# A change to a kernel

A Trainium2 kernel in raw Bass. Each change is traced through the code before it is run; then its result is given, and at the end why.

## The inputs

The reference program's inputs, by name, type and shape:

~~~text
L0_attn_x: float32 [2, 512, 256]
L0_attn_in_proj_w: float32 [10272, 256]
L0_attn_conv_w: float32 [6144, 1, 4]
L0_attn_conv_b: float32 [6144]
L0_attn_dt_bias: float32 [32]
L0_attn_A_log: float32 [32]
L0_attn_D: float32 [32]
L0_attn_norm_w: float32 [4096]
L0_attn_out_proj_w: float32 [256, 4096]
L0_ffn_expert_bias: float32 [8]
L0_ffn_gate_w: float32 [8, 256]
L0_ffn_w1: float32 [8, 128, 256]
L0_ffn_w2: float32 [8, 256, 128]
L0_ffn_w3: float32 [8, 128, 256]
L0_ffn_sw1: float32 [128, 256]
L0_ffn_sw2: float32 [256, 128]
L0_ffn_sw3: float32 [128, 256]
L0_c: float32 [2, 256]
L0_wmod: float32 [256, 1536]
L1_attn_Wq: float32 [128, 256]
L1_attn_Wk: float32 [128, 256]
L1_attn_Wv: float32 [256, 256]
L1_attn_Wo: float32 [256, 256]
L1_ffn_w_shared1: float32 [256, 176]
L1_ffn_w_shared2: float32 [176, 256]
L1_ffn_w1: float32 [8, 256, 176]
L1_ffn_w2: float32 [8, 176, 256]
L1_ffn_w_router: float32 [256, 8]
L1_c: float32 [2, 256]
L1_wmod: float32 [256, 1536]
~~~

## The kernel

This version passes the check below. Parts that the changes do not touch are left out, as marked.

~~~python
from contextlib import ExitStack
import concourse.bass as bass
from concourse import mybir
B, S, D = 2, 512, 256
T = B * S
P = 128
KT = D // P
NT = T // P
TB = S // P
H = 32
G = 8
NG = 8
HG = H // NG
LN_EPS = 1e-5
RMS_EPS = 1e-6
E = 8
E1 = E + 1
HID1 = 176
FT = (E1, -(-E1 * HID1 // P))
# ... lines 20 to 24 left out
N = B * H
FIRST = 4
ORDER = [HG * k + m for k in list(range(0, NG, 2)) + list(range(1, NG, 2)) for m in range(HG)]
NEG = -3.0e38
CST = 3 * P + H + E * E + QG + 2 * K
C_STACK = 3 * P
C_LOWER = C_STACK + H
C_BLOCK = C_LOWER + E * E
C_IOTA = C_BLOCK + QG
# ... lines 34 to 40 stand in the diff
    with ctx:
        def sb(name, shape, dt=fp32):
            return ctx.enter_context(nc.sbuf_tensor(name, shape, dt))
        def sem(name):
            return ctx.enter_context(nc.semaphore(name))
        bank = [ctx.enter_context(nc.psum_tensor(f"bank{n}", [P, 512], fp32)) for n in range(8)]
        x_sb = sb("x_sb", [P, NT, D])
        acc = sb("acc", [P, NT, D])
        xT = sb("xT", [P, 4, S])
        hT = xT[:, :, :].rearrange("p (k c) s -> p k (c s)", k=KT)
        hTs = sb("hTs", [P, 2, KT, T], bf16)
        cst = sb("cst", [P, CST])
        ident, tri, ones = cst[:, 0:P], cst[:, P:2 * P], cst[:, 2 * P:3 * P]
        identb = sb("identb", [P, P], bf16)
        cT = sb("cT", [P, 2 * KT * B])
        sc = sb("sc", [P, 2 * KT * B])
        mods = sb("mods", [P, 2, 4, KT, B])
        gm = sb("gm", [P, 2, 2, B, D])
        small = sb("small", [P, 2 * H + E])
# ... lines 60 to 65 left out
        router = sb("router", [P, 2, KT, E])
# ... lines 67 to 69 left out
        def sb(name, shape, dt=fp32):
            return scan.enter_context(nc.sbuf_tensor(name, shape, dt))
# ... lines 72 to 81 left out
        BT = sb("BT", [P, S])
        ug = sb("ug", [P, 2, S])
# ... lines 84 to 107 stand in the diff
        ysq = sb("ysq", [P, S])
        sqa = sb("sqa", [P, 2, S])
        ssv = sb("ssv", [P, TB])
        rg = sb("rg", [P, TB])
# ... lines 112 to 118 left out
        def sb(name, shape, dt=fp32):
            return later.enter_context(nc.sbuf_tensor(name, shape, dt))
        sel = sb("sel", [PIECES * E1, sum(FT) * P], bf16)
        F1 = max(FT)
        w13 = sb("w13", [P, F1, 512])
# ... lines 124 to 135 stand in the diff
        cbT = sb("cbT", [PIECES * E1, T], bf16)
        r1 = sb("r1", [P, NT])
# ... lines 138 to 140 left out
        fth = sb("fth", [P, 2, S])
        fg = sb("fg", [P, S])
# ... lines 143 to 150 stand in the diff
        wqk = sb("wqk", [P, 2, KT, P])
        wv = sb("wv", [P, KT, D])
        wo = sb("wo", [P, KT, D])
# ... lines 154 to 189 left out
        names = ("d_cst d_x d_c d_wm0 d_wm1 d_small d_wbc d_out "
                 "modp_done gmod_done sc_done mods_done gm_done thc_done scb_done "
                 "dve_seq pool_seq act_seq xh_done tr_done hT_done hts_done "
                 "dtp_done dtz_done dta_done dcs_done dex_done cs_done csT_p csr_done d_csd e_dt "
                 "bcp_done wbs_hi wbs_done idb_done "
                 "c_proj c_raw c_step c_th c_bc c_mm c_evac c_cbm d_chn "
# ... lines 196 to 203 stand in the diff
                 "a_code a_cT a_cTc a_oh a_gat a_vw a_iota a_vwt a_oc a_oT a_mask "
                 " a_Q a_tb a_arg a_E a_PV a_O5 a_qT a_qm a_att a_attT a_attc a_out a_x").split()
        q = {n: sem(n) for n in names}
        d_wA = [sem(f"d_wA{n}") for n in range(4)]
# ... lines 208 to 213 stand in the diff
        ROOT = 12
        def rsqrt_steps(dve, out, v, tmp, step, first):
            n = first
            nc.vector.tensor_scalar(tmp[0].bitcast(i32), v.bitcast(i32), 1, None,
                                    ALU.logical_shift_right).then_inc(step, 1)
            dve.wait_ge(step, n + 1)
# ... lines 220 to 242 left out
        def _(sp):
# ... lines 244 to 254 left out
            def load_slot(s):
# ... lines 256 to 263 left out
                if s % HG == HG - 1 and (h3 := head(s - 3)):
# ... lines 265 to 268 left out
                    sp.dma_start(wB[:, k % 2], io["wob"][hid:hid + HG].rearrange("h p d -> p h d")).then_inc(d_wB[k % 2], 16)
            sp.wait_ge(q["csr_done"], 1)
            for b in range(B):
                sp.dma_start(csd[b].rearrange("h (t n) -> (h t) n", n=P), csr[:, b * P:(b + 1) * P]).then_inc(q["d_csd"], 16)
            sp.wait_ge(q["d_csd"], 16 * B)
            for s in range(N + 3):
                load_slot(s)
# ... lines 276 to 294 stand in the diff
                return store()
            sp.dma_start(wqk[:], io["wqk"]).then_inc(q["d_attn"], 16)
            sp.dma_start(wv[:], io["wv"]).then_inc(q["d_attn"], 16)
            sp.dma_start(wo[:], io["wo"]).then_inc(q["d_attn"], 16)
            for pc, ready in enumerate(("a_q0", "a_q2", "a_qp")):
                sp.wait_ge(q[ready], 1)
# ... lines 301 to 310 left out
        def _(pe):
# ... lines 312 to 323 left out
            def gates():
                for L in range(2):
                    w = (wm, wm1)[L]
                    for n, m in enumerate((2, 5)):
                        for b in range(B):
                            o = (L * 2 + n) * B + b
                            for kt in range(KT):
                                last = nc.tensor.matmul(
                                    bank[o // 2][:, (o % 2) * D:(o % 2 + 1) * D],
                                    scb[:, (L * KT + kt) * B + b, :], w[:, kt, m * D:(m + 1) * D],
                                    start=kt == 0, stop=kt == KT - 1)
# ... lines 335 to 349 stand in the diff
            pe.wait_ge(q["d_small"], 64)
            for t in range(NT):
                for kt in range(KT):
# ... lines 353 to 401 left out
            def group_slot(s):
# ... lines 403 to 416 left out
                    turn_keys(bank[7])
                if r == 3:
# ... lines 419 to 424 stand in the diff
                    n, b, hid = h0
                    w = (wAh[:, n % 4, :], wAl[:, n % 2, :])
# ... lines 427 to 429 left out
                    else:
                        pe.wait_ge(q["cv_step"], 3 * n)
                    split_product(bank[0][:, :], lambda a, kt: w[a][:, kt * P:(kt + 1) * P],
                                  lambda a, kt: hTs[:, a, kt, b * S:(b + 1) * S]).then_inc(q["px"], 1)
                if e and e[0] == 0:
                    k = e[1]
# ... lines 436 to 445 stand in the diff
                    if n:
                        pe.wait_ge(q["xdt_done"], n)
# ... lines 448 to 453 left out
                if h2:
# ... lines 455 to 461 left out
                    last.then_inc(q["py"], 1)
                if e:
                    t, k = e
                    if t == 0:
                        pe.wait_ge(q["wo_done"], HG * (k + 1))
# ... lines 467 to 476 stand in the diff
                    pe.wait_ge(q["M_done"], n + 1)
                    if n:
                        pe.wait_ge(q["yc_done"], n)
# ... lines 480 to 495 left out
                if h0:
# ... lines 497 to 499 left out
                    split_product(bank[1][:, :], lambda a, kt: w[a][:, (KT + kt) * P:(KT + kt + 1) * P],
                                  lambda a, kt: hTs[:, a, kt, b * S:(b + 1) * S]).then_inc(q["pg"], 1)
            pe.wait_ge(q["wbs_done"], 1)
            pe.wait_ge(q["hts_done"], 4)
            pe.wait_ge(q["gm_done"], 4)
            first_rows(0)
            first_rows(1)
            for gq in range(FIRST):
# ... lines 508 to 528 stand in the diff
                    f, b, par = m % nf, m // nf, m % 2
                    n = number(f, b)
                    if n > 1:
                        pe.wait_ge(q["fa_done"], n - 1)
                    pe.wait_ge(q["fw_done"], (FT[0] if L else 0) + f + 1)
# ... lines 534 to 542 left out
                def rows_out(m):
                    f, b = m % nf, m // nf
                    pe.wait_ge(q["w2_done"], (FT[0] if L else 0) + f + 1)
                    pe.wait_ge(q["fhs_done"], number(f, b) + 1)
                    for t in range(TB):
                        for a, c in ((0, 0), (0, 1), (1, 0)):
                            last = nc.tensor.matmul(bank[6 + t // 2][:, (t % 2) * D:(t % 2 + 1) * D],
# ... lines 550 to 573 stand in the diff
                        for o in (6, 7):
# ... lines 575 to 581 stand in the diff
            def heads():
                transposed_rows(2)
                pe.wait_ge(q["d_attn"], 48)
                for b in range(B):
                    pe.wait_ge(q["hT_done"], 8 + KT * (b + 1))
# ... lines 587 to 594 left out
                def tokens_first(b):
# ... lines 596 to 610 left out
                    cT_ = bank[2][:, :].bitcast(bf16)
# ... lines 612 to 700 left out
            pe.wait_ge(q["a_x"], B)
            experts(1)
        @block.scalar
# ... lines 704 to 717 stand in the diff
            act.wait_ge(q["dtz_done"], 2)
            nc.scalar.activation(dtmp[:, 1], dtmp[:, 1], ACT.Exp).then_inc(q["act_seq"], 1)
            act.wait_ge(q["act_seq"], 1)
            nc.scalar.activation(dtmp[:, 1], dtmp[:, 1], ACT.Ln, bias=1.0).then_inc(q["act_seq"], 1)
            nc.scalar.activation(small[:, H:2 * H], small[:, H:2 * H], ACT.Exp).then_inc(q["act_seq"], 1)
# ... lines 723 to 725 left out
            def group_taps(gq, m, pa):
                last = nc.scalar.activation(ub(gq, m), pa, ACT.Identity, scale=bcp[:, gq % G, m, 3:4],
                                            bias=bcp[:, gq % G, m, 4:5])
# ... lines 729 to 778 left out
            def scan_slot(s):
# ... lines 780 to 803 left out
                if h0:
# ... lines 805 to 809 left out
                    for t in range(TB):
                        last = nc.scalar.activation(rel[:, t * P:(t + 1) * P], csb[:, n % 2, t * P:(t + 1) * P], ACT.Relu,
                                                    scale=-1.0, bias=cs[:, b * TB + t, hid:hid + 1])
# ... lines 813 to 845 left out
                first_evac(gq - 1)
# ... lines 847 to 873 stand in the diff
                for f in range(nf):
                    nc.scalar.activation(w2s[:, 0, f, :], w2[:, f, :], ACT.Copy).then_inc(q["w2_hi"], 1)
                def hidden(m):
# ... lines 877 to 882 left out
                    if L == 0:
                        nc.scalar.activation(sS[:, par, :], bank[3 * par + 2][:, :], ACT.Copy).then_inc(q["fs_c"], 1)
# ... lines 885 to 887 left out
                    else:
                        nc.scalar.activation(fth[:, par, :], bank[3 * par][:, :], ACT.Tanh, scale=0.5)\
# ... lines 890 to 895 stand in the diff
            def heads():
                modulate(2, 1)
# ... lines 898 to 904 left out
                def pieces(b, between):
                    for side in range(2):
# ... lines 907 to 909 left out
                        nc.scalar.activation(kd[:, side, :], ks[:, b, :], ACT.Identity,
                                             bias=ext[:, b, side:side + 1]).then_inc(q["a_kd"], 1)
# ... lines 912 to 939 left out
                def turned(b):
# ... lines 941 to 945 left out
                for b in range(B):
                    def part(i, n):
# ... lines 948 to 993 left out
        def _(dve):
            count = [0]
            def link(ins):
                count[0] += 1
                ins.then_inc(q["dve_seq"], 1)
                dve.wait_ge(q["dve_seq"], count[0])
# ... lines 1000 to 1006 left out
            def row_stats(b0, b1):
                for t in range(b0 * TB, b1 * TB):
                    last = nc.vector.bn_stats(stats[:, t, :], x_sb[:, t, :])
                link(last)
                for t in range(b0 * TB, b1 * TB):
                    last = nc.vector.bn_aggr(mv[:, t, :], stats[:, t, :])
                link(last)
                part = slice(b0 * TB, b1 * TB)
                link(nc.vector.tensor_scalar(nwt[:, 2, part], mv[:, part, 1], LN_EPS, None, ALU.add))
            def row_roots(b0, b1):
                part = slice(b0 * TB, b1 * TB)
                rsqrt_steps(dve, rstd[:, part], nwt[:, 2, part], (nwt[:, 0, part], nwt[:, 1, part]), q["dve_seq"],
                            count[0])
                count[0] += NWT
            def normal_rows(b0, b1):
                for b in range(b0, b1):
                    for t in range(b * TB, (b + 1) * TB):
                        last = nc.vector.tensor_scalar(acc[:, t, :], x_sb[:, t, :], mv[:, t, 0:1], rstd[:, t:t + 1],
                                                       ALU.subtract, ALU.mult)
                    last.then_inc(q["xh_done"], 1)
            def normalise(b0, b1):
# ... lines 1028 to 1041 stand in the diff
                for m in (1, 3):
                    last = nc.vector.tensor_scalar(mods[:, L, m], mods[:, L, m], 1.0, None, ALU.add)
# ... lines 1044 to 1114 left out
            def group_slot(s):
# ... lines 1116 to 1123 left out
                dve.wait_ge(q["c_raw"], 2 * gq + r + 1)
                for d in (1, 2, 3):
# ... lines 1126 to 1131 stand in the diff
                    if n > 0:
                        dve.wait_ge(q[name], n)
# ... lines 1134 to 1165 left out
                            nc.vector.tensor_copy(s_of(0), bank[4][:, 0:P]).then_inc(q["rc_step"], 1)
# ... lines 1167 to 1193 left out
                if h0:
# ... lines 1195 to 1198 left out
                    nc.vector.scalar_tensor_tensor(out=xT[:, n % 4, :], in0=bank[2][:, :], scalar=1.0, in1=u[:, n % 2, :],
                                                   op0=ALU.add, op1=ALU.mult).then_inc(q["xT_done"], 1)
                root(9, 10, 11)
                if e:
                    t, k = e
                    if t == 0:
                        dve.wait_ge(q["rg_step"], ROOT * (k + 1))
# ... lines 1206 to 1215 stand in the diff
                    dve.wait_ge(step, base + k)
                t0, t1 = nwt[:, 0, 0:TB], nwt[:, 1, 0:TB]
                if k == 0:
                    dve.wait_ge(q["ssq_done"], ng + 1)
                    ins = nc.vector.tensor_scalar(ssv[:], bank[4][:, S - P:S - P + TB], 1.0 / (HG * P), 16 * RMS_EPS,
                                                  ALU.mult, ALU.add)
                elif k == 1:
                    ins = nc.vector.tensor_scalar(t0.bitcast(i32), ssv[:].bitcast(i32), 1, None,
                                                  ALU.logical_shift_right)
                elif k == 2:
                    if ng:
                        dve.wait_ge(q["oa_done"], TB * ng)
                    ins = nc.vector.tensor_scalar(rg[:].bitcast(i32), t0.bitcast(i32), -1.0, float(0x5f3759df),
                                                  ALU.mult, ALU.add)
                elif k % 3 == 0:
                    ins = nc.vector.tensor_tensor(t0, rg[:], rg[:], ALU.mult)
                elif k % 3 == 1:
                    ins = nc.vector.scalar_tensor_tensor(out=t1, in0=t0, scalar=-0.5, in1=ssv[:], op0=ALU.mult,
                                                         op1=ALU.mult)
                else:
                    ins = nc.vector.scalar_tensor_tensor(out=rg[:], in0=t1, scalar=1.5, in1=rg[:], op0=ALU.add,
                                                         op1=ALU.mult)
                ins.then_inc(step, 1)
            dve.wait_ge(q["e_dt"], 2)
            dve.wait_ge(q["bcp_done"], 1)
# ... lines 1241 to 1305 stand in the diff
                    def since(name, m):
                        if type(m) is not int or m > 0:
                            dve.wait_ge(q[name], m)
                    if L == 0:
                        dve.wait_ge(q["fs_c"], n + 1)
# ... lines 1311 to 1335 left out
                def add_experts(b):
# ... lines 1337 to 1341 left out
                    link(last)
                    part = slice(b * TB, (b + 1) * TB)
                    nc.vector.tensor_tensor(x_sb[:, part, :], x_sb[:, part, :], xo[:], ALU.add).then_inc(q["xf_done"], 1)
# ... lines 1345 to 1350 stand in the diff
            experts(0)
            if stop == 1:
                return
            def heads():
# ... lines 1355 to 1393 left out
                def choice_ends(b, part):
                    done = TK * b + 1 + 2 * (K // 8)
                    for side in range(2):
# ... lines 1397 to 1402 left out
                        else:
                            ins = nc.vector.scalar_tensor_tensor(out=code[:, side, :], in0=rk[:, side, :],
# ... lines 1405 to 1422 left out
                    nc.vector.tensor_tensor(x_sb[:, part, :], x_sb[:, part, :], xo1, ALU.add).then_inc(q["a_x"], 1)
# ... lines 1424 to 1541 left out
        def _(pool):
            count = [0]
            def link(ins):
                count[0] += 1
                ins.then_inc(q["pool_seq"], 1)
                pool.wait_ge(q["pool_seq"], count[0])
# ... lines 1548 to 1628 left out
            def heads():
# ... lines 1630 to 1633 left out
                for b in range(B):
                    def piece(m, done, out, n, qq):
                        pool.wait_ge(q[done], 4 * b + n + 1)
                        view = pvr[:, qq, :].rearrange("p (t h) -> p t h", t=TB)
                        return nc.gpsimd.tensor_tensor(view if out is None else out, view, PV[:, :, m, :, qq], ALU.subtract)
                    for n, qq in enumerate((2, 3, 0, 1)):
# ... lines 1640 to 1647 stand in the diff
            heads()
# ... lines 1649 to 1651 left out
def kernel(**inputs):
# ... lines 1653 to 1658 left out
    I, GN = H * P, G * P
    rows = a("L0_attn_in_proj_w")
# ... lines 1661 to 1663 left out
    gate = km(rows[0:I].reshape(H, P, D))
# ... lines 1665 to 1673 left out
    chn = np.concatenate([
# ... lines 1675 to 1682 left out
    lower = np.tril(np.ones((E, E), f32), -1).reshape(1, E * E)
# ... lines 1684 to 1689 left out
    sel = np.concatenate([(e[None] == np.arange(E1)[:, None]).astype(f32) for e in expert], axis=1)
    w13_0 = np.stack([km(np.concatenate([a("L0_ffn_w1"), a("L0_ffn_sw1")[None]])),
                      km(np.concatenate([a("L0_ffn_w3"), a("L0_ffn_sw3")[None]]))], axis=2).reshape(P, E1, 512)
    w2_0 = np.concatenate([a("L0_ffn_w2"), a("L0_ffn_sw2")[None]]).transpose(2, 0, 1)
# ... lines 1694 to 1696 left out
    w13_1 = in1.reshape(KT, P, FT[1], P).transpose(1, 2, 0, 3).reshape(P, FT[1], 256)
    out1 = np.concatenate([a("L1_ffn_w2"), a("L1_ffn_w_shared2")[None]]).reshape(E1 * HID1, D)
    w2_1 = np.concatenate([out1, np.zeros((pad, D), f32)]).reshape(FT[1], P, D).transpose(1, 0, 2)
    router = np.stack([a("L0_ffn_gate_w").T, a("L1_ffn_w_router")]).reshape(2, KT, P, E).transpose(2, 0, 1, 3)
    wqk = np.stack([a("L1_attn_Wq").T, a("L1_attn_Wk").T]).reshape(2, KT, P, P).transpose(2, 0, 1, 3)
# ... lines 1702 to 1708 stand in the diff
        "cT": np.stack([a("L0_c"), a("L1_c")]).reshape(2, B, KT, P).transpose(3, 0, 2, 1).reshape(P, 2 * KT * B),
        "wmod": np.stack([a("L0_wmod"), a("L1_wmod")]).reshape(2, KT, P, 6 * D).transpose(0, 2, 1, 3),
        "small": np.concatenate([a("L0_attn_dt_bias"), a("L0_attn_A_log"), a("L0_ffn_expert_bias")]),
# ... lines 1712 to 1715 left out
    io = {n: nc.dram_tensor(f"in_{n}", v.shape, mybir.dt.from_np(v.dtype), kind="ExternalInput").ap()
          for n, v in feeds.items()}
    io["out"] = nc.dram_tensor("out", (T, D), mybir.dt.float32, kind="ExternalOutput").ap()
# ... lines 1719 to 1721 left out
~~~

## The check

Each version is built for the chip and then run in the instruction-level simulator with its race detector on. The run must end, and the outputs must be finite and agree with the reference within bounds. A version can fail by a data race, a semaphore race, a deadlock, NaN or inf, wrong values, a read of memory that it has not written, or a refusal by the build. The simulator fills memory that was never written with NaN and refuses most reads of bytes that still belong to an earlier tile. The race detector takes semaphore waits and drains, with what follows from them, as order. Queue order serves between TensorE's matmuls and transposes, except in the row-tile case below; on another engine it does not order a compute instruction's write after an earlier compute instruction's read, whatever the distance. It also counts as data races, when nothing orders them, two engines on one PSUM bank and 32-partition quadrant, reads included; two matmuls from different row tiles of one tiling mode into one bank and quadrant; and two Pool instructions in which different Q7 cores both read or both write the same 16 partitions, the cores being counted from each operand's start partition. A wait on an engine's compute instruction covers its earlier compute instructions. Most reads of SBUF or PSUM bytes last written under another tensor's name are refused, padding included.

## Change 1, to the kernel above

~~~diff
--- before.py
+++ after.py
@@ -34,7 +34,7 @@
 CH = 8
 PIECES = 3
 def build_block(nc, io, stop=None):
-    fp32, bf16, i32 = mybir.dt.float32, mybir.dt.bfloat16, mybir.dt.int32
+    fp32, bf16, i32, u16 = mybir.dt.float32, mybir.dt.bfloat16, mybir.dt.int32, mybir.dt.uint16
     ALU = mybir.AluOpType
     ACT = mybir.ActivationFunctionType
     ctx = ExitStack()
@@ -84,24 +84,24 @@
         wA = sb("wA", [P, 4, 512])
         wAh = wA[:, :, :].bitcast(bf16).rearrange("p a (n c) -> p a n c", c=2)[:, :, :, 1]
         wAl = sb("wAl", [P, 2, 512], bf16)
-        wB = sb("wB", [P, 2, HG, D])
-        chn = sb("chn", [P, H, CH])
         u = sb("u", [P, 2, S])
         thx = sb("thx", [P, 2, S])
         thg = sb("thg", [P, S])
-        gs = sb("gs", [P, 4, S])
         rel = sb("rel", [P, S])
-        scb = gs[:, 0:2, :].rearrange("p a (b n) -> p (a b) n", n=P)
         Em = sb("Em", [P, 2, S - P])
         Mm = sb("Mm", [P, 2, S])
+        xbuf = sb("xbuf", [P, 2 * S + 6 * (S - P)])
+        gs = sb("gs", [P, 4, S])
+        yv = sb("yv", [P, 2, S])
+        chn = sb("chn", [P, H, CH])
+        wB = sb("wB", [P, 2, HG, D])
+        scb = gs[:, 0:2, :].rearrange("p a (b n) -> p (a b) n", n=P)
         dtmp = Mm[:, :, :].rearrange("p a (b t h) -> p (a b) t h", t=NT, h=H)
         csq = dtmp[:, 0].rearrange("p t h -> p (t h)")
         csr = dtmp[:, 1].rearrange("p t h -> p (t h)")
-        xbuf = sb("xbuf", [P, 2 * S + 6 * (S - P)])
         Xdt = xbuf[:, 0:2 * S].rearrange("p (a n) -> p a n", a=2)
         Xw, CE, St = (xbuf[:, 2 * S + 2 * m * (S - P):2 * S + 2 * (m + 1) * (S - P)].rearrange("p (a n) -> p a n", a=2)
                       for m in range(3))
-        yv = sb("yv", [P, 2, S])
         def ub(gq, m):
             return (yv if gq < FIRST and gq % 2 else ug)[:, m, :]
         yb = sb("yb", [P, 8, S])
@@ -124,12 +124,10 @@
         w13s = sb("w13s", [P, 2, F1, 512], bf16)
         w2 = sb("w2", [P, F1, D])
         w2s = sb("w2s", [P, 2, F1, D], bf16)
-        selw = w2[0:PIECES * E1, :, :].rearrange("p f d -> p (f d)")[:, 0:sum(FT) * P]
         pr = sb("pr", [P, NT, E])
         prb = sb("prb", [P, NT, E])
-        rank = sb("rank", [P, NT, E])
-        cmpa = sb("cmpa", [P, NT, E, E])
-        cmpb = sb("cmpb", [P, NT, E, E])
+        best = sb("best", [P, NT, 8])
+        rest = sb("rest", [P, NT, E])
         comb = sb("comb", [P, NT, E1])
         cpt = sb("cpt", [P, NT, E1])
         cpb = sb("cpb", [P, NT, PIECES, E1], bf16)
@@ -143,8 +141,8 @@
         hf = sb("hf", [P, 3, S])
         hfh = hf[:, :, :].bitcast(bf16).rearrange("p f (n c) -> p f n c", c=2)[:, :, :, 1]
         hfl = sb("hfl", [P, 3, S], bf16)
+        zerob = sb("zerob", [P, P + S], bf16)
         xo = sb("xo", [P, TB, D])
-        zerob = sb("zerob", [P, P + S], bf16)
         later.close()
         def sb(name, shape, dt=fp32):
             return ctx.enter_context(nc.sbuf_tensor(name, shape, dt))
@@ -196,8 +194,8 @@
                  "wsplit wo_done px raw_done tr_x xdt_done pg thg_done gs_done e_done rel_done L_done "
                  "M_done c0_done cv_step thx_done xT_done xw_done ce_done ps rc_step py yc_done "
                  "yb_done ysq_done sq_add ssq_done out_done rg_step oa_done "
-                 "x1_done "
-                 "d_sel d_w13 d_w2 d_attn sel_done zb_done "
+                 ""
+                 "d_sel d_w13 d_w2 d_attn zb_done "
                  "rt_p rt_act rt_dve cp_done cpT_p cbT_done fw_hi fw_done "
                  "fu fs_c fa_done fth_done fh_done fhs_done w2_hi w2_done fout fg_done xf_done "
                  "a_qk a_v a_qkc a_q0 a_q1 a_q2 a_qp d_qst a_sel tk0 tk1 a_e8 a_ext a_kd a_kT a_pvs a_p0 a_p1 a_p2 a_pv "
@@ -208,6 +206,7 @@
         d_wB = [sem(f"d_wB{n}") for n in range(2)]
         d_cb = [sem(f"d_cb{n}") for n in range(2)]
         QB, VB = (0, 1, 3, 4), (2, 5)
+        DRAIN = (6, 7, 5, 2)
         GB = (0, 4)
         block = ctx.enter_context(nc.Block())
         NWT = 11
@@ -276,19 +275,20 @@
             def experts_load(L):
                 n = FT[L]
                 if L == 0:
-                    sp.wait_ge(q["x1_done"], 1)
+                    sp.wait_ge(q["py"], N)
+                    sp.wait_ge(q["rc_step"], 3 * N)
+                    sp.wait_ge(q["yc_done"], N)
                 else:
                     sp.wait_ge(q["a_x"], B)
-                sp.dma_start(selw, io["sel"]).then_inc(q["d_sel"], 16)
-                sp.dma_start(w13[:, 0:n, 0:io[f"w13_{L}"].shape[2]], io[f"w13_{L}"]).then_inc(q["d_w13"], 16)
-                sp.wait_ge(q["sel_done"], L + 1)
+                early = 3
+                w = io[f"w13_{L}"]
+                sp.dma_start(w13[:, 0:early, 0:w.shape[2]], w[:, 0:early]).then_inc(d_wA[L], 16)
+                sp.dma_start(sel[:].bitcast(u16), io["sel"]).then_inc(q["d_sel"], 16)
+                sp.dma_start(w13[:, early:n, 0:w.shape[2]], w[:, early:n]).then_inc(q["d_w13"], 16)
                 sp.dma_start(w2[:, 0:n, :], io[f"w2_{L}"]).then_inc(q["d_w2"], 16)
             def store():
                 sp.dma_start(io["out"].rearrange("(t p) d -> p t d", p=P), x_sb[:]).then_inc(q["d_out"], 16)
                 sp.wait_ge(q["d_out"], 16)
-            if stop == 0:
-                sp.wait_ge(q["x1_done"], 1)
-                return store()
             experts_load(0)
             sp.wait_ge(q["xf_done"], B)
             if stop == 1:
@@ -335,15 +335,30 @@
                 last.then_inc(q["gmod_done"], 1)
             pe.wait_ge(q["sc_done"], 1)
             modulation(0)
+            def turned_rows(n, b, ft, out):
+                pe.wait_ge(q["xh_done"], n * B + b + 1)
+                for t in range(TB):
+                    last = nc.tensor.transpose(out[:, t * P:(t + 1) * P],
+                                               acc[:, b * TB + t, ft * P:(ft + 1) * P], ident)
+                last.then_inc(q["tr_done"], 1)
             def transposed_rows(n):
                 for b in range(B):
-                    pe.wait_ge(q["xh_done"], n * B + b + 1)
                     for ft in range(KT):
-                        for t in range(TB):
-                            last = nc.tensor.transpose(
-                                bank[b * KT + ft][:, t * P:(t + 1) * P],
-                                acc[:, b * TB + t, ft * P:(ft + 1) * P], ident)
-                        last.then_inc(q["tr_done"], 1)
+                        turned_rows(n, b, ft, bank[b * KT + ft])
+            def routes(L, b, out):
+                pe.wait_ge(q["hT_done"], 4 * (2 * L + 1) + KT * (b + 1))
+                for t in range(TB):
+                    for kt in range(KT):
+                        last = nc.tensor.matmul(out[:, t * E:(t + 1) * E], hT[:, kt, (b * TB + t) * P:(b * TB + t + 1) * P],
+                                                router[:, L, kt, :], start=kt == 0, stop=kt == KT - 1)
+                last.then_inc(q["rt_p"], 1)
+            def turned_weights(L, b, out):
+                pe.wait_ge(q["cp_done"], B * L + b + 1)
+                cT_ = out.bitcast(bf16)
+                for t in range(TB):
+                    last = nc.tensor.transpose(cT_[0:PIECES * E1, t * P:(t + 1) * P],
+                                               cpb[:, b * TB + t, :, :].rearrange("p a e -> p (a e)"), identb[:])
+                last.then_inc(q["cpT_p"], 1)
             pe.wait_ge(q["d_cst"], 16)
             transposed_rows(0)
             pe.wait_ge(q["hT_done"], 4)
@@ -419,6 +434,16 @@
                     pe.wait_ge(q["c_evac"], 2 * gq + 1)
                     pe.wait_ge(q["c_bc"], 2 * gq + 2)
                     meet(gq, bank[7])
+            def out_product(t, k, out):
+                for m in range(HG):
+                    last = nc.tensor.matmul(out[:, 0:D], yb[:, HG * (k % 2) + m, t * P:(t + 1) * P],
+                                            wB[:, k % 2, m, :], start=m == 0, stop=m == HG - 1)
+                last.then_inc(q["out_done"], 1)
+            def square_sums(k):
+                for t in range(TB):
+                    last = nc.tensor.matmul(bank[4][:, S - P + t:S - P + t + 1], sqa[:, k % 2, t * P:(t + 1) * P],
+                                            ones[:, 0:1], start=True, stop=True)
+                last.then_inc(q["ssq_done"], 1)
             def scan_slot(s):
                 h0, h1, h2, e = head(s), head(s - 1), head(s - 2), out_tile(s)
                 if h0:
@@ -436,10 +461,7 @@
                     if s - 1 < N:
                         pe.wait_ge(q["rc_step"], 3 * (s - 1))
                     pe.wait_ge(q["sq_add"], 3 * (k + 1))
-                    for t in range(TB):
-                        last = nc.tensor.matmul(bank[4][:, S - P + t:S - P + t + 1], sqa[:, k % 2, t * P:(t + 1) * P],
-                                                ones[:, 0:1], start=True, stop=True)
-                    last.then_inc(q["ssq_done"], 1)
+                    square_sums(k)
                 if h1:
                     n = h1[0]
                     pe.wait_ge(q["xT_done"], n + 1)
@@ -467,10 +489,7 @@
                         pe.wait_ge(q["yb_done"], HG * (k + 1))
                     if TB * k + t:
                         pe.wait_ge(q["oa_done"], TB * k + t)
-                    for m in range(HG):
-                        last = nc.tensor.matmul(bank[6][:, 0:D], yb[:, HG * (k % 2) + m, t * P:(t + 1) * P],
-                                                wB[:, k % 2, m, :], start=m == 0, stop=m == HG - 1)
-                    last.then_inc(q["out_done"], 1)
+                    out_product(t, k, bank[6])
                 if h1:
                     n = h1[0]
                     pe.wait_ge(q["xdt_done"], n + 1)
@@ -508,21 +527,37 @@
                 if gq + 2 < FIRST:
                     first_rows(gq + 2)
                 first_products(gq)
-            for s in range(N + 6):
+            for s in range(N + 2):
+                if s == N + 1:
+                    pe.wait_ge(q["cv_step"], 3 * N)
+                    pe.wait_ge(q["gs_done"], N)
+                    for ft in range(KT):
+                        turned_rows(1, 0, ft, bank[ft])
                 scan_slot(s)
-            if stop == 0:
-                return
+            def drain():
+                k = N // HG - 1
+                pe.wait_ge(q["wo_done"], N)
+                pe.wait_ge(q["yb_done"], N)
+                pe.wait_ge(q["oa_done"], TB * k)
+                out_product(0, k, bank[DRAIN[0]])
+                pe.wait_ge(q["rc_step"], 3 * N)
+                pe.wait_ge(q["sq_add"], 3 * (k + 1))
+                square_sums(k)
+                out_product(1, k, bank[DRAIN[1]])
+                routes(0, 0, bank[3])
+                pe.wait_ge(q["yc_done"], N)
+                out_product(2, k, bank[DRAIN[2]])
+                pe.wait_ge(q["xT_done"], N)
+                pe.wait_ge(q["xdt_done"], N)
+                out_product(3, k, bank[DRAIN[3]])
+            drain()
             def experts(L):
                 n0, nf = 2 * L + 1, FT[L]
                 w13n = 2 if L == 0 else 1
-                transposed_rows(n0)
-                for t in range(NT):
-                    if t % TB == 0:
-                        pe.wait_ge(q["hT_done"], 4 * n0 + KT * (t // TB + 1))
-                    for kt in range(KT):
-                        last = nc.tensor.matmul(bank[6][:, t * E:(t + 1) * E], hT[:, kt, t * P:(t + 1) * P],
-                                                router[:, L, kt, :], start=kt == 0, stop=kt == KT - 1)
-                last.then_inc(q["rt_p"], 1)
+                if L:
+                    transposed_rows(n0)
+                    for b in range(B):
+                        routes(L, b, bank[6][:, b * TB * E:(b + 1) * TB * E])
                 def number(f, b):
                     return (FT[0] * B if L else 0) + nf * b + f
                 def products(m):
@@ -550,24 +585,44 @@
                                                     (hfh, hfl)[a][:, m % 3, t * P:(t + 1) * P], w2s[:, c, f, :],
                                                     start=False, stop=False, skip_group_check=True)
                     last.then_inc(q["fout"], 1)
-                pe.wait_ge(q["hts_done"], 4 * (L + 2))
+                def second_batch(m):
+                    free = bank[3 * ((m + 1) % 2) + 2]
+                    if m in (2, 3, 4, 6):
+                        pe.wait_ge(q["fs_c"], m + 2)
+                    if m in (2, 3):
+                        turned_rows(1, 1, m - 2, free)
+                    if m == 4:
+                        routes(0, 1, free)
+                    if m == 6:
+                        turned_weights(0, 1, free)
+                pe.wait_ge(q["hts_done"], 6 if L == 0 else 12)
                 products(0)
+                if L == 0:
+                    pe.wait_ge(q["rt_act"], 1)
+                    pe.wait_ge(q["rg_step"], ROOT * (N // HG - 1) + 1)
                 products(1)
-                pe.wait_ge(q["cp_done"], L + 1)
-                cT_ = bank[7][:, :].bitcast(bf16)
-                for t in range(NT):
-                    last = nc.tensor.transpose(cT_[0:PIECES * E1, t * P:(t + 1) * P],
-                                               cpb[:, t, :, :].rearrange("p a e -> p (a e)"), identb[:])
-                last.then_inc(q["cpT_p"], 1)
-                pe.wait_ge(q["cbT_done"], L + 1)
+                pe.wait_ge(q["d_sel"], 16 * (L + 1))
+                if L == 0:
+                    pe.wait_ge(q["oa_done"], N)
+                for b in range(1 if L == 0 else B):
+                    turned_weights(L, b, bank[7][:, b * S // 2:(b + 1) * S // 2])
+                pe.wait_ge(q["cbT_done"], B * L + (1 if L == 0 else B))
                 pe.wait_ge(q["zb_done"], L + 1)
-                pe.wait_ge(q["sel_done"], L + 1)
                 select(0)
                 select(1)
                 for m in range(B * nf):
                     if m + 2 < B * nf:
+                        if L == 0 and m + 2 == nf:
+                            pe.wait_ge(q["hts_done"], 8)
+                            pe.wait_ge(q["cbT_done"], B)
+                        if L == 0 and m in (3, 4):
+                            pe.wait_ge(q["hT_done"], 4 + KT + m - 2)
+                        if L == 0 and m == 5:
+                            pe.wait_ge(q["rt_act"], 2)
                         products(m + 2)
                         select(m + 2)
+                    if L == 0:
+                        second_batch(m)
                     if m % nf == 0:
                         if m:
                             pe.wait_ge(q["xf_done"], L * B + m // nf)
@@ -575,7 +630,6 @@
                             nc.tensor.matmul(bank[o][:, :], zerob[:, 0:P], zerob[:, P:], start=True, stop=False,
                                              skip_group_check=True)
                     rows_out(m)
-            pe.wait_ge(q["x1_done"], 1)
             experts(0)
             if stop == 1:
                 return
@@ -704,14 +758,16 @@
         def _(act):
             act.wait_ge(q["d_c"], 16)
             nc.scalar.activation(sc[:], cT[:], ACT.Tanh, scale=0.5).then_inc(q["thc_done"], 1)
+            def modulated(n, L, b, ft, rows):
+                act.wait_ge(q["tr_done"], 4 * n + b * KT + ft + 1)
+                nc.scalar.activation(hT[:, ft, b * S:(b + 1) * S], rows[:, :], ACT.Identity,
+                                     bias=mods[:, L, 2 * (n % 2), ft, b:b + 1],
+                                     scale=mods[:, L, 2 * (n % 2) + 1, ft, b:b + 1]).then_inc(q["hT_done"], 1)
             def modulate(n, L):
                 act.wait_ge(q["mods_done"], L + 1)
                 for b in range(B):
                     for ft in range(KT):
-                        act.wait_ge(q["tr_done"], 4 * n + b * KT + ft + 1)
-                        nc.scalar.activation(hT[:, ft, b * S:(b + 1) * S], bank[b * KT + ft][:, :], ACT.Identity,
-                                             bias=mods[:, L, 2 * (n % 2), ft, b:b + 1],
-                                             scale=mods[:, L, 2 * (n % 2) + 1, ft, b:b + 1]).then_inc(q["hT_done"], 1)
+                        modulated(n, L, b, ft, bank[b * KT + ft])
             modulate(0, 0)
             act.wait_ge(q["d_wbc"], 16)
             nc.scalar.activation(wbs[:, 0], wbf, ACT.Copy).then_inc(q["wbs_hi"], 1)
@@ -847,27 +903,31 @@
             first_evac(FIRST - 1)
             for s in range(N + 2):
                 scan_slot(s)
-            if stop == 0:
-                return
             def experts(L):
                 n0, nf = 2 * L + 1, FT[L]
                 w = 512 if L == 0 else 256
                 base = FT[0] * B if L else 0
-                modulate(n0, L)
-                act.wait_ge(q["d_w13"], 16 * (L + 1))
-                if L:
-                    act.wait_ge(q["a_x"], B)
+                def gate(b, logits):
+                    act.wait_ge(q["rt_p"], b + 1)
+                    nc.scalar.activation(pr[:, b * TB:(b + 1) * TB, :].rearrange("p t e -> p (t e)"), logits, ACT.Tanh,
+                                         scale=0.5).then_inc(q["rt_act"], 1)
                 def high_half(f):
                     nc.scalar.activation(w13s[:, 0, f, 0:w], w13[:, f, 0:w], ACT.Copy).then_inc(q["fw_hi"], 1)
-                for f in range(2 if L == 0 else nf):
+                if L == 0:
+                    act.wait_ge(q["yc_done"], N)
+                    for ft in range(KT):
+                        modulated(1, 0, 0, ft, bank[ft])
+                    gate(0, bank[3][:, 0:TB * E])
+                else:
+                    modulate(n0, L)
+                    act.wait_ge(q["a_x"], B)
+                act.wait_ge(d_wA[L], 16 * (N // 4 + 1 if L == 0 else N // 4 + 1))
+                for f in range(3):
                     high_half(f)
-                if L == 0:
-                    act.wait_ge(q["rt_p"], 1)
-                    nc.scalar.activation(pr[:].rearrange("p t e -> p (t e)"), bank[6][:, 0:NT * E], ACT.Tanh,
-                                         scale=0.5).then_inc(q["rt_act"], 1)
-                    for f in range(2, nf):
-                        high_half(f)
-                else:
+                act.wait_ge(q["d_w13"], 16 * (L + 1))
+                for f in range(3, nf):
+                    high_half(f)
+                if L:
                     act.wait_ge(q["rt_dve"], 1)
                     nc.scalar.activation(pr[:], pr[:], ACT.Exp).then_inc(q["rt_act"], 1)
                 act.wait_ge(q["d_w2"], 16 * (L + 1))
@@ -890,6 +950,10 @@
                             .then_inc(q["fth_done"], 1)
                 for m in range(B * nf):
                     hidden(m)
+                    if L == 0 and m in (3, 4):
+                        modulated(1, 0, 1, m - 3, bank[3 * (m % 2) + 2])
+                    if L == 0 and m == 5:
+                        gate(1, bank[5][:, 0:TB * E])
             experts(0)
             if stop == 1:
                 return
@@ -1028,14 +1092,16 @@
                 row_stats(b0, b1)
                 row_roots(b0, b1)
                 normal_rows(b0, b1)
+            def split_part(n, b, ft):
+                dve.wait_ge(q["hT_done"], 4 * n + b * KT + ft + 1)
+                part = slice(b * S, (b + 1) * S)
+                link(nc.vector.tensor_copy(hTs[:, 0, ft, part], hT[:, ft, part]))
+                nc.vector.tensor_tensor(hTs[:, 1, ft, part], hT[:, ft, part], hTs[:, 0, ft, part],
+                                        ALU.subtract).then_inc(q["hts_done"], 1)
             def split_rows(n):
                 for b in range(B):
                     for ft in range(KT):
-                        dve.wait_ge(q["hT_done"], 4 * n + b * KT + ft + 1)
-                        part = slice(b * S, (b + 1) * S)
-                        link(nc.vector.tensor_copy(hTs[:, 0, ft, part], hT[:, ft, part]))
-                        nc.vector.tensor_tensor(hTs[:, 1, ft, part], hT[:, ft, part], hTs[:, 0, ft, part],
-                                                ALU.subtract).then_inc(q["hts_done"], 1)
+                        split_part(n, b, ft)
             def take_modulation(L):
                 dve.wait_ge(q["modp_done"], L + 1)
                 link(nc.vector.tensor_copy(mods[:, L].rearrange("p b c d -> p (b c d)"), bank[4][:, 0:16]))
@@ -1126,6 +1192,16 @@
                     if d > 1:
                         dve.wait_ge(q["c_step"], 6 * gq + 3 * r + d - 1)
                     group_tap(gq, r, d, bank[7])
+            def out_added(t, k, out):
+                row = k // NG * TB + t
+                nc.vector.scalar_tensor_tensor(out=acc[:, row, :], in0=out[:, 0:D], scalar=rg[:, t:t + 1],
+                                               in1=acc[:, row, :], op0=ALU.mult, op1=ALU.add).then_inc(q["oa_done"], 1)
+            def gated_rows(b):
+                part = slice(b * TB, (b + 1) * TB)
+                dve.wait_ge(q["oa_done"], H * (b + 1))
+                link(nc.vector.tensor_tensor(acc[:, part, :], acc[:, part, :],
+                                             gm[:, 0, 0, b, :].unsqueeze(1).to_broadcast([P, TB, D]), ALU.mult))
+                link(nc.vector.tensor_tensor(x_sb[:, part, :], x_sb[:, part, :], acc[:, part, :], ALU.add))
             def scan_slot(s):
                 h0, h1, h2, e = head(s), head(s - 1), head(s - 2), out_tile(s)
                 def since(name, n):
@@ -1206,10 +1282,16 @@
                     if TB * k + t:
                         dve.wait_ge(q["oa_done"], TB * k + t)
                     dve.wait_ge(q["out_done"], TB * k + t + 1)
-                    row = k // NG * TB + t
-                    nc.vector.scalar_tensor_tensor(out=acc[:, row, :], in0=bank[6][:, 0:D], scalar=rg[:, t:t + 1],
-                                                   in1=acc[:, row, :], op0=ALU.mult, op1=ALU.add).then_inc(q["oa_done"], 1)
+                    out_added(t, k, bank[6])
                 group_slot(s)
+                if s == N - 14:
+                    gated_rows(0)
+                if s == N - 12:
+                    row_stats(0, 1)
+                if s == N - 10:
+                    row_roots(0, 1)
+                if s == N - 8:
+                    normal_rows(0, 1)
             def root_step(k, ng):
                 step, base = q["rg_step"], ROOT * ng
                 if ng or k:
@@ -1241,65 +1323,95 @@
             for gq in range(FIRST):
                 first_group(gq)
             clamp_gates(0)
-            for s in range(N + 6):
+            for s in range(N + 2):
                 scan_slot(s)
-            dve.wait_ge(q["oa_done"], TB * NG * B)
-            for b in range(B):
-                part = slice(b * TB, (b + 1) * TB)
-                link(nc.vector.tensor_tensor(acc[:, part, :], acc[:, part, :],
-                                             gm[:, 0, 0, b, :].unsqueeze(1).to_broadcast([P, TB, D]), ALU.mult))
-            nc.vector.tensor_tensor(x_sb[:], x_sb[:], acc[:], ALU.add).then_inc(q["x1_done"], 1)
-            dve.wait_ge(q["x1_done"], 1)
-            if stop == 0:
-                return
             def experts(L):
                 n0, nf = 2 * L + 1, FT[L]
                 base = FT[0] * B if L else 0
-                normalise(L, B)
-                dve.wait_ge(q["d_sel"], 16 * (L + 1))
-                nc.vector.tensor_copy(sel[:], selw).then_inc(q["sel_done"], 1)
-                nc.vector.memset(zerob[:], 0.0).then_inc(q["zb_done"], 1)
-                split_rows(n0)
+                def scores(b):
+                    part = slice(b * TB, (b + 1) * TB)
+                    dve.wait_ge(q["rt_act"], b + 1)
+                    link(nc.vector.tensor_scalar(pr[:, part], pr[:, part], 0.5, 0.5, ALU.mult, ALU.add))
+                    link(nc.vector.tensor_tensor(prb[:, part], pr[:, part],
+                                                 small[:, 2 * H:2 * H + E].unsqueeze(1).to_broadcast([P, TB, E]), ALU.add))
+                def two_best(crit, b0, b1):
+                    part = slice(b0 * TB, b1 * TB)
+                    for t in range(b0 * TB, b1 * TB):
+                        last = nc.vector.max(best[:, t, :], crit[:, t, :])
+                    link(last)
+                    link(nc.vector.memset(best[:, part, 2:8], -NEG))
+                    for t in range(b0 * TB, b1 * TB):
+                        last = nc.vector.match_replace(rest[:, t, :], best[:, t, :], crit[:, t, :], NEG)
+                    nc.vector.memset(comb[:, part, E:E1], 1.0)
+                    link(last)
+                    link(nc.vector.scalar_tensor_tensor(out=comb[:, part, 0:E], in0=rest[:, part], scalar=NEG,
+                                                        in1=pr[:, part], op0=ALU.is_equal, op1=ALU.mult))
+                def weight_pieces(b0, b1):
+                    part = slice(b0 * TB, b1 * TB)
+                    link(nc.vector.tensor_copy(cpb[:, part, 0, :], comb[:, part]))
+                    link(nc.vector.tensor_tensor(cpt[:, part], comb[:, part], cpb[:, part, 0, :], ALU.subtract))
+                    link(nc.vector.tensor_copy(cpb[:, part, 1, :], cpt[:, part]))
+                    nc.vector.tensor_tensor(cpb[:, part, 2, :], cpt[:, part], cpb[:, part, 1, :], ALU.subtract)\
+                        .then_inc(q["cp_done"], b1 - b0)
+                def keep_weights(b, turned):
+                    dve.wait_ge(q["cpT_p"], 2 * B if L else b + 1)
+                    nc.vector.tensor_copy(cbT[:, b * S:(b + 1) * S], turned.bitcast(bf16)[0:PIECES * E1, 0:S])\
+                        .then_inc(q["cbT_done"], 1)
                 if L == 0:
-                    dve.wait_ge(q["rt_act"], 1)
-                    link(nc.vector.tensor_scalar(pr[:], pr[:], 0.5, 0.5, ALU.mult, ALU.add))
-                    link(nc.vector.tensor_tensor(prb[:], pr[:],
-                                                 small[:, 2 * H:2 * H + E].unsqueeze(1).to_broadcast([P, NT, E]), ALU.add))
-                    crit = prb
+                    k = N // HG - 1
+                    for ft in range(KT):
+                        split_part(1, 0, ft)
+                    link(nc.vector.memset(zerob[:], 0.0))
+                    for step in range(ROOT):
+                        root_step(step, k)
+                    dve.wait_ge(q["rg_step"], ROOT * (k + 1))
+                    for t in range(2):
+                        dve.wait_ge(q["out_done"], TB * k + t + 1)
+                        out_added(t, k, bank[DRAIN[t]])
+                    scores(0)
+                    two_best(prb, 0, 1)
+                    for t in range(2, TB):
+                        dve.wait_ge(q["out_done"], TB * k + t + 1)
+                        out_added(t, k, bank[DRAIN[t]])
+                    weight_pieces(0, 1)
+                    dve.sem_inc(q["zb_done"], 1)
+                    gated_rows(1)
+                    keep_weights(0, bank[7][:, 0:S // 2])
+                    row_stats(1, B)
                 else:
-                    dve.wait_ge(q["rt_p"], 2)
+                    normalise(1, B)
+                    nc.vector.memset(zerob[:], 0.0).then_inc(q["zb_done"], 1)
+                    split_rows(n0)
+                    dve.wait_ge(q["rt_p"], 2 * B)
                     z = bank[6][:, 0:NT * E].rearrange("p (t e) -> p t e", t=NT)
                     link(nc.vector.tensor_reduce(r1[:], z, mybir.AxisListType.X, ALU.max))
                     nc.vector.tensor_tensor(pr[:], z, r1[:].unsqueeze(2).to_broadcast([P, NT, E]), ALU.subtract)\
                         .then_inc(q["rt_dve"], 1)
-                    dve.wait_ge(q["rt_act"], 2)
+                    dve.wait_ge(q["rt_act"], B + 1)
                     link(nc.vector.tensor_reduce(r1[:], pr[:], mybir.AxisListType.X, ALU.add))
                     link(nc.vector.reciprocal(r1[:], r1[:]))
                     link(nc.vector.tensor_tensor(pr[:], pr[:], r1[:].unsqueeze(2).to_broadcast([P, NT, E]), ALU.mult))
-                    crit = pr
-                theirs = crit[:].unsqueeze(2).to_broadcast([P, NT, E, E])
-                own = crit[:].unsqueeze(3).to_broadcast([P, NT, E, E])
-                lower = cst[:, C_LOWER:C_LOWER + E * E].rearrange("p (a c) -> p a c", a=E).unsqueeze(1)\
-                    .to_broadcast([P, NT, E, E])
-                nc.vector.tensor_tensor(cmpa[:], theirs, own, ALU.is_gt)
-                link(nc.vector.tensor_tensor(cmpb[:], theirs, own, ALU.is_equal))
-                link(nc.vector.tensor_tensor(cmpb[:], cmpb[:], lower, ALU.mult))
-                link(nc.vector.tensor_tensor(cmpa[:], cmpa[:], cmpb[:], ALU.add))
-                link(nc.vector.tensor_reduce(rank[:], cmpa[:], mybir.AxisListType.X, ALU.add))
-                nc.vector.memset(comb[:, :, E:E1], 1.0)
-                link(nc.vector.scalar_tensor_tensor(out=comb[:, :, 0:E], in0=rank[:], scalar=2.0, in1=pr[:],
-                                                    op0=ALU.is_lt, op1=ALU.mult))
-                if L:
+                    two_best(pr, 0, B)
                     link(nc.vector.tensor_reduce(r1[:], comb[:, :, 0:E], mybir.AxisListType.X, ALU.add))
                     link(nc.vector.reciprocal(r1[:], r1[:]))
                     link(nc.vector.tensor_tensor(comb[:, :, 0:E], comb[:, :, 0:E],
                                                  r1[:].unsqueeze(2).to_broadcast([P, NT, E]), ALU.mult))
-                link(nc.vector.tensor_copy(cpb[:, :, 0, :], comb[:]))
-                link(nc.vector.tensor_tensor(cpt[:], comb[:], cpb[:, :, 0, :], ALU.subtract))
-                link(nc.vector.tensor_copy(cpb[:, :, 1, :], cpt[:]))
-                nc.vector.tensor_tensor(cpb[:, :, 2, :], cpt[:], cpb[:, :, 1, :], ALU.subtract).then_inc(q["cp_done"], 1)
-                dve.wait_ge(q["cpT_p"], L + 1)
-                nc.vector.tensor_copy(cbT[:], bank[7][:, :].bitcast(bf16)[0:PIECES * E1, :]).then_inc(q["cbT_done"], 1)
+                    weight_pieces(0, B)
+                    for b in range(B):
+                        keep_weights(b, bank[7][:, b * S // 2:(b + 1) * S // 2])
+                def second_batch(m):
+                    if m == 0:
+                        row_roots(1, B)
+                        normal_rows(1, B)
+                    if m in (4, 5):
+                        split_part(1, 1, m - 4)
+                    if m == 5:
+                        scores(1)
+                        two_best(prb, 1, B)
+                    if m == 6:
+                        weight_pieces(1, B)
+                    if m == 7:
+                        keep_weights(1, bank[5][:, :])
                 def hidden(m):
                     n, par = base + m, m % 2
                     b0, b1, b2 = (bank[3 * par + m][:, :] for m in range(3))
@@ -1345,6 +1457,8 @@
                     dve.wait_ge(q["xf_done"], L * B + b + 1)
                 for m in range(B * nf):
                     hidden(m)
+                    if L == 0:
+                        second_batch(m)
                     if m > nf and m % nf == 1:
                         add_experts(m // nf - 1)
                 add_experts(B - 1)
@@ -1640,8 +1754,6 @@
                         piece(0, "a_p0", None, n, qq).then_inc(q["a_p1"], 1)
                     for n, qq in enumerate((2, 3, 0, 1)):
                         piece(1, "a_p2", PV[:, :, 2, :, qq], n, qq).then_inc(q["a_pv"], 1)
-            if stop == 0:
-                return
             low_halves(0)
             if stop == 1:
                 return
@@ -1702,7 +1814,7 @@
     wv = a("L1_attn_Wv").reshape(P, 2, D).transpose(2, 1, 0).reshape(KT, P, D).transpose(1, 0, 2)
     wo = a("L1_attn_Wo").T.reshape(KT, P, D).transpose(1, 0, 2)
     feeds = {
-        "sel": np.tile(sel, (PIECES, 1)), "w13_0": w13_0, "w2_0": w2_0, "w13_1": w13_1, "w2_1": w2_1,
+        "sel": (np.tile(sel, (PIECES, 1)) * 0x3F80).astype(np.uint16), "w13_0": w13_0, "w2_0": w2_0, "w13_1": w13_1, "w2_1": w2_1,
         "router": router, "wqk": wqk, "wv": wv, "wo": wo,
         "x": a("L0_attn_x").reshape(T, D),
         "cst": consts,
~~~

### Trace

1. Hunks in order.
- `u16` added.
- Scan scope reordered: `wA, wAl, u, thx, thg, rel, Em, Mm, xbuf, gs, yv, chn, wB`, then `yb`.
- `selw`, `rank`, `cmpa`, `cmpb` dropped; `best`, `rest` added; `zerob` moves before `xo`.
- `x1_done`, `sel_done` dropped; `DRAIN = (6, 7, 5, 2)`.
- SP: `experts_load(0)` waits on `py`, `rc_step`, `yc_done`; `w13` is split over `d_wA[L]` and `d_w13`; `sel` is loaded as u16.
- PE: helpers; N+2 slots; `turned_rows(1, 0, ft, bank[ft])`; `drain()`; `second_batch` on banks 2 and 5.
- ACT: `modulated`, `gate`, new waits.
- DVE: batch 0 finished in slots 50 to 56; `max` and `match_replace`; `second_batch`.
- Pool: `stop == 0` return dropped. Host: `sel` as bf16 bit patterns.

2. What the early loads overwrite. `sel` is the first `later` tile. `later` evidently reuses the scan bytes; the close of `scan` is left out. Bytes per partition:
- FT = (9, 13). `sel` is 22·128·2 = 5632, `w13` 26624, `w13s` 26624, `w2` 13312, `w2s` 13312.
- So `w13` spans 5632 to 32256, `w13s` to 58880, `w2` to 72192, `w2s` to 85504.
- The L = 0 loads reach 24064 (`w13`, 9 experts) and 58880 to 68096 (`w2`).
- Scan side, counted from `wA`: `wA` 0, `wAl` 8192, `u` 10240, `thx` 14336, `thg` 18432, `rel` 20480, `Em` 22528, `Mm` 25600, `xbuf` 29696, `gs` 43008, `yv` 51200, `chn` 55296, `wB` 56320, `yb` 64512.
- The offset of `wA` depends on the tiles of lines 72 to 81, which are left out; `BT` and `ug` alone add 6144.
- With that minimum, `wB` starts at 62464, inside the `w2` load, while `out_product` in `drain()` still reads `wB` and `yb`. One more 5632 bytes of unseen tiles puts `wB` past 68096. The move of `wB` to the end fits that reading, but the sum cannot be formed.
- `w2s` is written by ACT after `d_w2`; ACT has waited `rt_p` 1, which covers only the first two drain products. An overlap of `w2s` with `wB` would be open against `out_product(2)` and `out_product(3)`, unless an unseen wait orders it.

3. Small tiles after `w2s`. `pr` starts at 85504; `pr, prb, best, rest` take 1024, `comb, cpt` 576, `cpb` 432, `cbT` 2048. `zerob` lies past `r1`, unseen tiles, `fth` 4096, `fg` 2048, `hf` 6144, `hfl` 3072, so at or beyond about 105000. `yb` is 16384 bytes, followed by `ysq`, `sqa`, `ssv`, `rg`. With `wB` near 68096 or higher, `yb` spans roughly 76300 to 92700 or higher. Does `gate(0)` write `pr` over `yb` while the drain still reads it? k = 15 reads `yb[:, 4:8]`, the upper half. With an offset near 12000, that half is 84700 to 92900 and holds `pr`. `out_product(2)` and `(3)` come after `routes(0, 0)` on PE. With a larger offset, the upper `yb` moves above `pr`. The unseen sizes decide this; it stays an open risk.

4. `d_wA` count. N = 64, four slots, 16 loads each if one DMA per head (left out): 256, plus 16 = 272 = `16 * (N // 4 + 1)`. L = 0 uses `d_wA[0]`, L = 1 uses `d_wA[1]`, each once. The counts agree.

5. `xh_done`, `tr_done`, `hT_done`. The first pass gives `xh_done` 2; slot 56 gives 3, met by `n * B + b + 1` = 3. `tr_done` goes 5, 6 on banks 0, 1; ACT waits 5, 6 and raises `hT_done` to 6, which `routes(0, 0)` needs (4 + 2). Batch 1: `xh_done` 4 at DVE m = 0, `tr_done` 7, 8, `hT_done` 8, `hts_done` 8. `heads` then sees its old numbering.

6. `hT` aliases `xT`: ft = 0, 1 of batch 0 are slots 0 and 2. ACT waits `yc_done` N before writing. The readers of `xT` are left out; the wait is placed to cover the last head.

7. Batch 0 rows. `gated_rows(0)` at s = 50 waits `oa_done` 32; with N+6 slots the last tile t = 3, k = 15 was at s = 69, so tile j falls at j + 6, and tile 31 at s = 37. Slots up to 65 give 60 tiles = `TB * k`, and the drain adds 4. Later tiles touch rows 4 to 7 only. `row_roots(0, 1)` uses `nwt[:, 0, 0:TB]`, shared with `root_step`; s = 54 is a t = 0 slot, after `rg_step` reached `ROOT * (k + 1)`, so no chain is mid-way unless an unseen `root` call starts one in that slot.

8. Drain banks.
- Bank 6 is freed by `oa_done` 60.
- Bank 5 waits `yc_done` N; bank 2 waits `xT_done` and `xdt_done`.
- `routes` into bank 3 follows `hT_done` 6, behind ACT's `yc_done` wait.
- `products(0)` writes banks 0, 1 after `hts_done` 6; `products(1)` writes 3, 4 after `rt_act` 1 and `rg_step` 181, the read of bank 4.
- `oa_done` N precedes bank 7, the selects and the zero matmuls on 6, 7. The zero matmul on bank 7 follows `cbT_done` 1.

9. `second_batch` banks. PE at m = 2 uses `free` = bank 5, after `fs_c` 4, the ACT copy of select(3). ACT at m = 3 reads `bank[3 * 1 + 2]` = 5. PE m = 3 uses bank 2; ACT m = 4 reads 2. `select(5)` waits `hT_done` 7, `select(6)` waits 8. `routes` at m = 4 goes to bank 5 after `fs_c` 6; `select(7)` waits `rt_act` 2. At m = 6, `fs_c` 8 then `turned_weights` into bank 5; `select(9)` at m = 7 waits `cbT_done` 2. Each reuse has its wait.

10. Deadlock? PE at m = 2 needs DVE `second_batch(0)`, after `hidden(0)` only. PE at m = 4 needs `hT_done` 8 from ACT m = 4, after `hidden(4)`, whose products were issued at m = 2. PE m = 6 needs `cp_done` 2 after DVE `hidden(6)`; DVE `scores(1)` needs ACT m = 5. PE m = 7 needs `keep_weights(1)` after `hidden(7)`, products issued at m = 5. No cycle among printed waits.

11. Same-engine order. `out_added` for t = 0, 1 has no self-wait but writes distinct rows; `gated_rows(1)` waits `oa_done` 64. `sem_inc(zb_done)` follows the linked memset. `two_best` links each stage; the `comb` memset writes a disjoint column. For L = 1, `keep_weights` waits `cpT_p` 4, avoiding a bank 7 collision. `rt_p` 4 and `rt_act` 3 match.

12. Values. 0x3F80 is bf16 1.0, and u16 to u16 needs no cast on SP. Filling `best[2:8]` with +3e38 leaves two matches, marked `NEG` and compared equal as fp32.

13. Weighing. Counts, banks and cycles close on printed lines. What stays open is aliasing: `later` tiles written while `wB`, `yb`, `sqa`, `rg` and `ssv` are live (steps 2, 3). An overlap could surface as a data race or as a refused read of bytes last written under another tensor's name, but no overlap is proven. The riskiest printed access is the reuse of bank 5, closed by `pe.wait_ge(q["fs_c"], m + 2)` and `cbT_done`. A pass is forecast, narrowly, with a race next.

Verdict before the run: it passes the check (chance of passing: 50 in 100).

### Result

The version passed the check. It also gave the right result on a Trainium2 chip.

## Why change 1 passed

A near version failed with a data race:

~~~text
PsumBankConflict: PSUM bank conflict (core 0): DVE READ(bank7) and the earlier PE WRITE(bank7) both use PSUM bank 7, partitions 0-31, and nothing orders them: the earlier instruction is PE instruction #3742 and engine DVE is only synchronized with PE instructions through #3738.
Prior Instruction I-5474 :  PE Matmult out=[dt.bfloat16@bank7_set+896:[[1024, 27], [1, 128]]] in=[dt.bfloat16@identb_set:[[128, 128], [1, 128]], dt.bfloat16@cpb_set+189:[[216, 128], [1, 27]]] start_tensor_calc=True stop_tensor_calc=True is_transpose=True tile_size=(128, 32) tile_position=(0, 0)  update:S[cpT_p]++1
[cut]
~~~

From that version to this one:

~~~diff
--- before.py
+++ after.py
@@ -1355,5 +1355,5 @@
                         .then_inc(q["cp_done"], b1 - b0)
                 def keep_weights(b, turned):
-                    dve.wait_ge(q["cpT_p"], B * L + b + 1)
+                    dve.wait_ge(q["cpT_p"], 2 * B if L else b + 1)
                     nc.vector.tensor_copy(cbT[:, b * S:(b + 1) * S], turned.bitcast(bf16)[0:PIECES * E1, 0:S])\
                         .then_inc(q["cbT_done"], 1)
~~~

The delicate place is bank 7 in `experts(1)`. The change splits the transposes of `cpb` by batch. For L = 1, PE runs `turned_weights` twice in a row, into `bank[7][:, b * S // 2:(b + 1) * S // 2]`, on partitions 0 to 26. `cpT_p` is 2 after L = 0, then 3 and 4.

The rule is in the check and in the Trainium skill, "PSUM — Partial Sum Buffer": two engines on one bank and 32-partition quadrant collide even at disjoint columns.

The line that keeps it right is `dve.wait_ge(q["cpT_p"], 2 * B if L else b + 1)`. Both L = 1 copies wait for 4, so all eight transposes are complete.

The near version waited for `B * L + b + 1`, which is 3 for b = 0. DVE then read batch 0's half while PE could still write batch 1's half. The message fits: I-5474 writes `bank7_set+896`, which is 512 + 3·128 bf16 elements, and reads `cpb_set+189`, which is 7·27. That is batch 1's last transpose. DVE was synchronized only through #3738, four instructions before #3742. The DVE instruction is cut from the message; #3738 is batch 0's last transpose, which raises `cpT_p` to 3, and the printed DVE read of bank 7 behind that wait is the copy in `keep_weights` for b = 0. No chip run of the near version is shown.

The trace in hindsight. Step 11 decided it: "`keep_weights` waits `cpT_p` 4, avoiding a bank 7 collision". Steps 8 and 9 traced most other bank reuses, with the banks of `products` and `select` inferred from their readers; they did not treat the drain's write into bank 7 by `out_product(1, k, bank[DRAIN[1]])`.

Steps 2 and 3 rested on left-out tile sizes and a guessed offset near 12000. Step 4 rested on the unseen `load_slot` count, step 6 on unseen `xT` readers, and step 7 on the unseen `out_tile` and `root` calls. The simulator pass shows no race from any aliasing of `later` tiles over `wB`, `yb`, `sqa`, `rg` and `ssv`, and no clash on `nwt`. Step 13 named bank 5 as riskiest; the near version broke on bank 7.

To carry over. When a write into one PSUM bank is split into column halves with a separate semaphore increment each, check that the reader of the first half waits for the last write into that bank and quadrant, not only for its own half, or that the later write waits for that reader.
